# A change to a kernel

A Trainium2 kernel in Tile for eight cores. Each change is traced through the code before it is run; then its result is given, and at the end why.

## The inputs

From the reference program:

~~~python
kernel_name = 'mk_adaln_d1_jaxref_r8_cde214'
_drawn_inputs = setup_float32
def setup_float32(seed: int=0):
    np.random.seed(seed)
    _w = jnp.asarray
    def _L0_attn_setup():
        import math
        import jax, jax.numpy as jnp
        import numpy as np
        N_HEADS = 16
        D_EMBED = 128
        key = jax.random.key(0)
        ks = jax.random.split(key, 5)
        b, l, d = (2, 256, D_EMBED)
        return {'x': jax.random.normal(ks[0], (b, l, d), dtype=jnp.float32), 'w_in': jax.random.normal(ks[1], (3 * d, d), dtype=jnp.float32) * 0.02, 'b_in': jax.random.normal(ks[2], (3 * d,), dtype=jnp.float32) * 0.02, 'w_out': jax.random.normal(ks[3], (d, d), dtype=jnp.float32) * 0.02, 'b_out': jax.random.normal(ks[4], (d,), dtype=jnp.float32) * 0.02}
    _L0_attn_in = _L0_attn_setup()
    def _L0_ffn_setup():
        import jax, jax.numpy as jnp
        import numpy as np
        B, S, D, E, F = (2, 256, 128, 14, 256)
        key = jax.random.key(0)
        k = jax.random.split(key, 4)
        h = jax.random.normal(k[0], (B, S, D), dtype=jnp.float32)
        router_w = jax.random.normal(k[1], (D, E), dtype=jnp.float32) * 0.02
        w1 = jax.random.uniform(k[2], (E, D, F), dtype=jnp.float32, minval=-1.0, maxval=1.0) * float(np.sqrt(6.0 / D))
        w2 = jax.random.uniform(k[3], (E, F, D), dtype=jnp.float32, minval=-1.0, maxval=1.0) * float(np.sqrt(6.0 / F))
        b1 = jnp.zeros((E, F), dtype=jnp.float32)
        b2 = jnp.zeros((E, D), dtype=jnp.float32)
        return {'h': h, 'router_w': router_w, 'w1': w1, 'b1': b1, 'w2': w2, 'b2': b2}
    _L0_ffn_in = _L0_ffn_setup()
    _L0_c = _w((lambda *s: np.random.randn(*s).astype(np.float32) * 0.05)(32, 128))
    _L0_wmod = _w((lambda *s: np.random.randn(*s).astype(np.float32) * 0.05)(128, 6 * 128) * 128 ** (-0.5))
    _d = {'L0_attn_x': _L0_attn_in['x'], 'L0_attn_w_in': _L0_attn_in['w_in'], 'L0_attn_b_in': _L0_attn_in['b_in'], 'L0_attn_w_out': _L0_attn_in['w_out'], 'L0_attn_b_out': _L0_attn_in['b_out'], 'L0_ffn_router_w': _L0_ffn_in['router_w'], 'L0_ffn_w1': _L0_ffn_in['w1'], 'L0_ffn_b1': _L0_ffn_in['b1'], 'L0_ffn_w2': _L0_ffn_in['w2'], 'L0_ffn_b2': _L0_ffn_in['b2'], 'L0_c': _L0_c, 'L0_wmod': _L0_wmod}
    _x0 = _d['L0_attn_x']
    _d['L0_attn_x'] = jax.random.normal(jax.random.fold_in(jax.random.key(0), 1), (32, 256, 128), dtype=_x0.dtype)
    del _x0
    return _d
def setup_float32(seed=0):
    import zlib
    import numpy as np
    out = dict(_drawn_inputs(seed))
    spreads = {'L0_ffn_b1': (0.0, 2.0), 'L0_ffn_b2': (0.0, 2.0)}
    factors = {'L0_attn_w_in': 4.175, 'L0_attn_b_in': 8.0, 'L0_attn_w_out': 4.152, 'L0_attn_b_out': 8.0}
    for name, (base, spread) in spreads.items():
        noise = np.random.default_rng([zlib.crc32(name.encode()), seed]).standard_normal(out[name].shape)
        drawn = base * np.exp(spread * noise) if base else spread * noise
        out[name] = jnp.asarray(drawn.astype(out[name].dtype))
    for name, factor in factors.items():
        out[name] = (out[name] * factor).astype(out[name].dtype)
    return out
def setup_inputs():
    return {k: jnp.asarray(v).astype(jnp.bfloat16) for k, v in setup_float32(0).items()}
~~~

## The kernel

This version passes the check below.

~~~python
from concourse import bass, mybir
F32 = mybir.dt.float32
BF16 = mybir.dt.bfloat16
FP16 = mybir.dt.float16
I32 = mybir.dt.int32
ALU = mybir.AluOpType
ACT = mybir.ActivationFunctionType
AX = mybir.AxisListType
ET = mybir.EngineType
NB = 4
E = 14
CAP = 48
S = E * CAP
KP = 112
KT = S // KP
W2 = 2 * CAP
CH = [(0, 5), (5, 10), (10, 14)]
MISS = 8192.0
ROUNDS = -(-256 // CAP)
PLAN = """
0V 2V 1V W W W 6P W 18A 5P W W 7P W 4P W W 8P 13P 73V 64T 3A 14P 17A 70V 65T 77V 72V 66T 71V 9P 76V 74V 30T 75V
19V 20V 11P 67V 15P 32T 16P 78A 21V 12P 31A 140V 131T 79V 23T 139V 22T 144V 33T 80V 133T 10P 143V 27V 81P 83A
84V 119T W 24V 34V W 134A 82P 25V 28V 91T 137V 35T 48P 26V 138V 92A 87T 41P 37V W 40V 36V 88A 42P 50T 141V 142V
38V 43P 44T 29V 145A 39V 68T 55V 135T 45A 49P 53V 69T 146V 46T 56V 54V 93T 147V 57V 89T 47A 51T 148P 97V 107A
58T 95V 85T 106A 149P 86T 96V 98V 59A 52A 132T 99V 150P 100V 136T 102V 101V 154T 60V 151P 103A 186T 90T 155A 94T
152T 104V 153T 112V 105V 158T 113V 110P 109A 157T 156T 114V 61T W 159A 108P 115V W 162V W 116V 173A 111P 163V
160T 117V 161T 167V W 166V 174A 118V 164V 120T 165V 121T W 122V W 168V W 169V 123V W 62V W 170A 204V W W 206V
205T 210V 207T 171V 212V 211T 179V 63A 172V 209A 124V 213T 180V 175P 178V 198T 181V 208A 176P 215V W W 177P 214A
W 182V 238T 183V 192A 199A 184V 222T 193P 185V 239A 194V 187T 219P 236T 223A 189V 218V 229T 190V 237A 216V 224T
125A 263V 230A 265V 264T 217P 257V 225A 266T 259V 258T 191V 126V 195V 127V 260T 196V 200T 220P 128V 262A 261V
231T 268A 129V 240T 197V 130V 267A 226T 241V 221P 232A 242V 289T 227V 201A 284T 228V 290A 282T 273V 285A 274V
270P 291T 271V 283A 233T 292A 286T 235V 269P 275T 234V 288V 250T 276A 287V 243T 252V 277T 251V 272P 244V 293T
245V 278A 188T 246T 295V 279T 294V 202V 247T 203V 280V 253T X 249V 248V 255V 296T 281V 254T 297A 298V 303T 256V
299T 304A 305V 300T 306T 302V 307T 301V 309V 308V
"""
BANKS = [
    3, 2, 3, 4, 3, 3, 6, 4, 4, 3, 6, 0, 1, 2, 6, 4, 6, 2, 5, 0, 6, 4, 4, 3, 1, 3, 0, 6, 2, 0, 5, 0, 0, 5, 5, 2, 3,
    3, 5, 4, 3, 3, 5, 5, 5, 6, 3, 1, 1, 2, 2, 2, 3, 2, 1, 1, 5, 1, 1, 2, 2,
]
def input_shard_spec():
    cores = ("core_a", "core_b", "hbm")
    return {"L0_attn_x": (cores, None, None), "L0_c": (cores, None)}
def kernel(tc, ins, outs):
    nc = tc.nc
    V, A, P, T = nc.vector, nc.scalar, nc.gpsimd, nc.tensor
    out = outs[0]
    x_d, c_d, wmod_d = ins["L0_attn_x"], ins["L0_c"], ins["L0_wmod"]
    w_in_d, b_in_d = ins["L0_attn_w_in"], ins["L0_attn_b_in"]
    w_out_d, b_out_d = ins["L0_attn_w_out"], ins["L0_attn_b_out"]
    rw_d, w1_d, b1_d = ins["L0_ffn_router_w"], ins["L0_ffn_w1"], ins["L0_ffn_b1"]
    w2_d, b2_d = ins["L0_ffn_w2"], ins["L0_ffn_b2"]
    with (
        tc.sbuf_pool(name="const", bufs=1) as cp,
        tc.psum_pool(name="banks", bufs=1) as pp,
    ):
        phys = [pp.tile([128, 512], F32, name=f"bank{i}") for i in range(8)]
        made = [0]
        def bank(dt=F32):
            p = phys[BANKS[made[0]] if made[0] < len(BANKS) else made[0] % 7]
            made[0] += 1
            return p[:] if dt == F32 else p[:].bitcast(dt)
        def sb(shape, dt, name):
            return cp.tile(shape, dt, name=name)
        ops = []
        def op(**variants):
            ops.append(variants)
        ct = sb([128, NB], BF16, "ct")
        x_sb = sb([128, NB, 256], BF16, "x_sb")
        wmod = sb([128, 768], BF16, "wmod")
        wout = sb([128, 128], BF16, "wout")
        win = sb([128, 3, 128], BF16, "win")
        binc = sb([128, 3], BF16, "binc")
        bout = sb([128, 1], BF16, "bout")
        rw = sb([128, E], BF16, "rw")
        w1 = sb([128, E, 128, 2], BF16, "w1")
        w2 = sb([128, E, 2, 128], BF16, "w2")
        b1 = sb([128, 256], BF16, "b1")
        b2 = sb([E, 128], BF16, "b2")
        def load_x(h):
            nc.sync.dma_start(
                out=x_sb[:, 2 * h : 2 * h + 2, :].rearrange("p b (j d) -> p b j d", j=2),
                in_=x_d[2 * h : 2 * h + 2].rearrange("b (p j) d -> p b j d", j=2),
            )
        nc.sync.dma_start(out=ct[:], in_=c_d[:, :].rearrange("b d -> d b"))
        load_x(0)
        nc.sync.dma_start(out=wmod[:], in_=wmod_d[:, :])
        nc.sync.dma_start(out=wout[:], in_=w_out_d[:, :])
        nc.sync.dma_start(out=win[:], in_=w_in_d[:, :].rearrange("(k p) d -> p k d", p=128))
        load_x(1)
        nc.sync.dma_start(out=binc[:], in_=b_in_d[:].rearrange("(k p) -> p k", p=128))
        nc.sync.dma_start(out=bout[:], in_=b_out_d[:].rearrange("(p o) -> p o", o=1))
        nc.sync.dma_start(out=rw[:], in_=rw_d[:, :])
        V.memset(b1[:], 0.0)
        nc.sync.dma_start(out=b1[0:E], in_=b1_d[:, :])
        nc.sync.dma_start(out=b2[:], in_=b2_d[:, :])
        for lo, hi in CH:
            nc.sync.dma_start(
                out=w1[:, lo:hi].rearrange("d e f i -> d e (f i)"), in_=w1_d[lo:hi].rearrange("e d f -> d e f"))
            nc.sync.dma_start(
                out=w2[:, lo:hi].rearrange("f e i d -> f e (i d)"),
                in_=w2_d[lo:hi].rearrange("e (f i) d -> f e (i d)", i=2))
        ones = sb([128, 128], BF16, "ones")
        onesf = sb([128, 128], F32, "onesf")
        eps = sb([128, 1], F32, "eps")
        warm = sb([128, 3], F32, "warm")
        ident = sb([128, 128], BF16, "ident")
        identf = sb([128, 128], F32, "identf")
        identh = sb([128, 128], FP16, "identh")
        cen = sb([128, 128], F32, "cen")
        pick = sb([128, 3, 16, 8], BF16, "pick")
        rwf = sb([128, E], F32, "rwf")
        desc = sb([128, E], F32, "desc")
        base = sb([1, E], BF16, "base")
        upper = sb([128, 128], BF16, "upper")
        iota_s = sb([128, S], FP16, "iota_s")
        iota_p = sb([128, KT], F32, "iota_p")
        op(V=lambda: V.memset(ones[:], 1.0))
        op(V=lambda: V.memset(onesf[:], 1.0))
        op(V=lambda: V.memset(eps[:], 1e-5))
        op(A=lambda: A.activation(warm[:, 0:1], onesf[:, 0:1], ACT.Tanh))
        def diagonal(t, src):
            return P.affine_select(t[:], src[:], [[1, 128]], ALU.is_equal, 0.0, base=0, channel_multiplier=-1)
        op(P=lambda: diagonal(ident, ones))
        for k in range(3):
            op(P=lambda k=k: P.affine_select(
                pick[:, k], ones[:].rearrange("p (h i) -> p h i", h=16),
                [[24, 16], [1, 8]], ALU.is_equal, 0.0, base=16 - 128 * k, channel_multiplier=-1))
        op(P=lambda: diagonal(identf, onesf))
        op(P=lambda: P.tensor_scalar(cen[:], identf[:], -1.0 / 128, None, ALU.add))
        op(P=lambda: P.tensor_copy(rwf[:], rw[:]))
        def iota(t, step, n, first, chan):
            return P.iota(t[:], [[step, n]], base=first, channel_multiplier=chan, allow_small_or_imprecise_dtypes=True)
        op(P=lambda: iota(desc, -1, E, E, 0))
        op(P=lambda: iota(base, CAP, E, 0, 0))
        op(P=lambda: P.affine_select(upper[:], ones[:], [[1, 128]], ALU.is_gt, 0.0, base=0, channel_multiplier=-1))
        op(P=lambda: iota(iota_s, 1, S, 0, 0))
        op(P=lambda: iota(iota_p, KP, KT, 0, 1))
        op(P=lambda: P.tensor_copy(identh[:], identf[:]))
        SA, CA1, SB, CB1 = range(4)
        th = sb([128, NB], F32, "th")
        hilo = sb([128, 2, NB], BF16, "hilo")
        sc = sb([128, NB], F32, "sc")
        op(A=lambda: A.activation(th[:], ct[:], ACT.Tanh, scale=0.5))
        op(A=lambda: A.activation(warm[:, 1:2], onesf[:, 0:1], ACT.Sqrt))
        op(V=lambda: V.scalar_tensor_tensor(hilo[:, 0, :], th[:], 1.0, ct[:], ALU.add, ALU.mult))
        op(V=lambda: V.scalar_tensor_tensor(sc[:], th[:], 1.0, ct[:], ALU.add, ALU.mult))
        op(V=lambda: V.tensor_tensor(hilo[:, 1, :], sc[:], hilo[:, 0, :], ALU.subtract))
        pm = [bank(), bank()]
        def mod_matmul(n, blk):
            o = pm[n > 1][:, n * NB : (n + 1) * NB]
            lhs = wmod[:, blk * 128 : (blk + 1) * 128]
            return [T.matmul(o, lhs, hilo[:, i, :], start=(i == 0), stop=(i == 1)) for i in range(2)]
        op(T=lambda: mod_matmul(0, 2) + mod_matmul(1, 5))
        op(T=lambda: mod_matmul(2, 0) + mod_matmul(3, 1) + mod_matmul(4, 3) + mod_matmul(5, 4))
        g2 = pm[0][:, 0 : 2 * NB]
        sgn = sb([128, 2 * NB], F32, "sgn")
        mag = sb([128, 2 * NB], F32, "mag")
        hg = sb([128, 2 * NB], F32, "hg")
        gb = sb([128, NB], F32, "gb")
        mod = sb([128, 4, NB], F32, "mod")
        op(V=lambda: V.tensor_scalar(sgn[:], g2, 0.0, 0.5, ALU.is_ge, ALU.subtract))
        op(V=lambda: V.tensor_tensor(mag[:], g2, sgn[:], ALU.mult))
        op(V=lambda: V.scalar_tensor_tensor(hg[:], mag[:], 0.25, sgn[:], ALU.max, ALU.mult))
        op(V=lambda: V.tensor_scalar(mod[:].rearrange("p k b -> p (k b)"), pm[1][:, 2 * NB : 6 * NB], 0.5, None,
                                     ALU.mult))
        op(V=lambda: V.tensor_scalar(mod[:, 1:4:2], mod[:, 1:4:2], 1.0, None, ALU.add))
        op(V=lambda: V.tensor_scalar(gb[:], hg[:, NB : 2 * NB], 2.0, None, ALU.mult))
        wot = sb([128, 128], BF16, "wot")
        wv = sb([128, 129], BF16, "wv")
        gmat = sb([128, 128], BF16, "gmat")
        kcol = sb([128, 1], F32, "kcol")
        kcolb = sb([128, 1], BF16, "kcolb")
        kcoll = sb([128, 1], BF16, "kcoll")
        diag = sb([128, NB, 128], BF16, "diag")
        wb = sb([128, NB, 128], BF16, "wb")
        pwt, pv, pgg = bank(BF16), bank(), bank()
        def copy(dst, src):
            op(A=lambda: A.copy(dst, src), V=lambda: V.tensor_copy(dst, src))
        def both(fn):
            op(V=lambda: fn(V), P=lambda: fn(P))
        def affine(dst, src, scale, bias):
            op(A=lambda: A.activation(dst, src, ACT.Identity, bias=bias, scale=scale),
               V=lambda: V.tensor_scalar(dst, src, scale, bias, ALU.mult, ALU.add))
        def affine3(dst, src, scale, bias):
            op(A=lambda: A.activation(dst, src, ACT.Identity, bias=bias, scale=scale),
               V=lambda: V.tensor_scalar(dst, src, scale, bias, ALU.mult, ALU.add),
               P=lambda: P.tensor_scalar(dst, src, scale, bias, ALU.mult, ALU.add))
        op(T=lambda: [T.transpose(pwt[:, 0:128], wout[:], ident[:])])
        copy(wot[:], pwt[:, 0:128])
        op(T=lambda: [T.matmul(pv[:, 0:128], pick[:, k].rearrange("p h i -> p (h i)"), win[:, k, :],
                               start=(k == 0), stop=False) for k in range(3)])
        op(T=lambda: [T.matmul(pv[:, 128:129], pick[:, k].rearrange("p h i -> p (h i)"), binc[:, k : k + 1],
                               start=False, stop=(k == 2)) for k in range(3)])
        copy(wv[:], pv[:, 0:129])
        op(T=lambda: [T.matmul(pgg[:, 0:129], wot[:], wv[:], start=True, stop=True)])
        copy(gmat[:], pgg[:, 0:128])
        op(V=lambda: V.tensor_tensor(kcol[:], pgg[:, 128:129], bout[:], ALU.add))
        op(V=lambda: V.tensor_copy(kcolb[:], kcol[:]))
        op(V=lambda: V.tensor_tensor(kcoll[:], kcol[:], kcolb[:], ALU.subtract))
        for b in range(NB):
            both(lambda e, b=b: e.tensor_scalar(diag[:, b], ident[:], hg[:, b : b + 1], 2.0, ALU.mult, ALU.mult))
        for h in range(2):
            pe = bank()
            op(T=lambda h=h, pe=pe: [T.matmul(
                pe[:, 0:256], gmat[:], diag[:, 2 * h : 2 * h + 2].rearrange("p b d -> p (b d)"),
                start=True, stop=True)])
            copy(wb[:, 2 * h : 2 * h + 2].rearrange("p b d -> p (b d)"), pe[:, 0:256])
        rwb = sb([128, 2, NB, E], F32, "rwb")
        rwt = sb([128, NB, E], F32, "rwt")
        gr = sb([128, NB, E], F32, "gr")
        rc2, gr2, wr2 = (sb([128, 2, NB, E], BF16, n) for n in ("rc2", "gr2", "wr2"))
        for k, row in enumerate((CB1, SB)):
            both(lambda e, k=k, row=row: e.tensor_tensor(
                rwb[:, k], rwf[:].unsqueeze(1).broadcast_to([128, NB, E]),
                mod[:, row].unsqueeze(2).broadcast_to([128, NB, E]), ALU.mult))
        prw, prt, pwr = bank()[:, 0 : NB * E], bank()[:, 0 : NB * E], bank()[:, 0 : NB * E]
        def be(ap):
            return ap.rearrange("p b e -> p (b e)")
        op(T=lambda: [T.matmul(prw, cen[:], be(rwb[:, 0]), start=True, stop=True)])
        op(T=lambda: [T.matmul(prt, onesf[:], be(rwb[:, 1]), start=True, stop=True)])
        copy(be(rwt[:]), prt)
        copy(be(rc2[:, 0]), prw)
        op(V=lambda: V.tensor_tensor(be(rc2[:, 1]), prw, be(rc2[:, 0]), ALU.subtract))
        ga2 = hg[:, 0:NB].unsqueeze(2).broadcast_to([128, NB, E])
        prw3 = prw.rearrange("p (b e) -> p b e", e=E)
        op(V=lambda: V.scalar_tensor_tensor(gr[:], prw3, 2.0, ga2, ALU.mult, ALU.mult))
        copy(gr2[:, 0], gr[:])
        op(V=lambda: V.tensor_tensor(gr2[:, 1], gr[:], gr2[:, 0], ALU.subtract))
        op(T=lambda: [T.matmul(pwr, gmat[:], be(gr2[:, k]), start=(k == 0), stop=(k == 1)) for k in range(2)])
        copy(be(wr2[:, 0]), pwr)
        op(V=lambda: V.tensor_tensor(be(wr2[:, 1]), pwr, be(wr2[:, 0]), ALU.subtract))
        b2g = sb([128, NB, E], F32, "b2g")
        pb2 = bank(BF16)
        op(T=lambda: [T.transpose(pb2[:, 0:E], b2[:], ident[0:E, 0:E])])
        op(V=lambda: V.tensor_tensor(b2g[:], pb2[:, 0:E].unsqueeze(1).broadcast_to([128, NB, E]),
                                     gb[:].unsqueeze(2).broadcast_to([128, NB, E]), ALU.mult))
        x1 = sb([128, NB * 2, 128], F32, "x1")
        xn2b = sb([128, NB * 2, 128], BF16, "xn2b")
        slots = sb([128, NB * 2], F32, "slots")
        m2 = sb([128, NB * 2], F32, "m2")
        slotb = sb([128, NB, 256], FP16, "slotb")
        wgt = sb([128, NB * 2], F32, "wgt")
        pcnt = phys[7][:, 256:512]
        def norm_stats(tag, src):
            st, mv = sb([128, 4, 6], F32, tag + "s"), sb([128, 4, 2], F32, tag + "m")
            r, nm = sb([128, 4], F32, tag + "r"), sb([128, 4], F32, tag + "n")
            for t in range(4):
                op(V=lambda t=t: V.bn_stats(st[:, t], src(t)))
            for t in range(4):
                op(V=lambda t=t: V.bn_aggr(mv[:, t], st[:, t]))
            op(A=lambda: A.activation(r[:], mv[:, :, 1], ACT.Sqrt, bias=eps[:]))
            op(V=lambda: V.reciprocal(r[:], r[:]))
            op(V=lambda: V.scalar_tensor_tensor(nm[:], mv[:, :, 0], -1.0, r[:], ALU.mult, ALU.mult))
            return r, nm
        def attention(h):
            xs = x_sb[:, 2 * h : 2 * h + 2].rearrange("p b (j d) -> p (b j) d", j=2)
            xn = sb([128, 4, 128], BF16, f"xn{h}")
            ht = sb([128, 2, 256], BF16, f"ht{h}")
            px, pxt, pts = [bank(), bank()], bank(BF16), [bank(BF16), bank(BF16)]
            xt = sb([128, 4, 128], BF16, f"xt{h}")
            pl = bank()[:, 0 : 4 * E].rearrange("p (t e) -> p t e", e=E)
            for g in range(2):
                op(T=lambda g=g: [T.matmul(px[g][:, 0:256], ident[:], x_sb[:, 2 * h + g], start=True, stop=False)])
            op(T=lambda: [T.transpose(pxt[:, t * 128 : (t + 1) * 128], xs[:, t], ident[:]) for t in range(4)])
            copy(xt[:].rearrange("p t d -> p (t d)"), pxt[:, 0:512])
            for g in range(2):
                op(T=lambda g=g: [T.matmul(
                    px[g][:, 0:256].rearrange("p (j d) -> p j d", j=2), kcolb[:].broadcast_to([128, 128]),
                    diag[:, 2 * h + g].unsqueeze(1).broadcast_to([128, 2, 128]), start=False, stop=False)])
            r, nm = norm_stats(f"l1{h}", lambda t: xs[:, t])
            for t in range(4):
                affine3(xn[:, t], xs[:, t], r[:, t : t + 1], nm[:, t : t + 1])
            pair = slice(2 * h, 2 * h + 2)
            op(T=lambda: [T.matmul(pl.rearrange("p (g j) e -> p g j e", g=2), kk[:].broadcast_to([128, 128]),
                                   gr2[:, m, pair].unsqueeze(2).broadcast_to([128, 2, 2, E]),
                                   start=(n == 0), stop=False)
                          for n, (kk, m) in enumerate(((kcolb, 0), (kcoll, 0), (kcolb, 1)))])
            op(T=lambda: [T.matmul(pl[:, t], xt[:, t], rc2[:, m, 2 * h + t // 2], start=False, stop=False)
                          for t in range(4) for m in range(2)])
            for g in range(2):
                b = 2 * h + g
                op(T=lambda g=g: [T.transpose(pts[g][:, j * 128 : (j + 1) * 128], xn[:, 2 * g + j], ident[:])
                                  for j in range(2)])
                affine(ht[:, g], pts[g][:, 0:256], mod[:, CA1, b : b + 1], mod[:, SA, b : b + 1])
                op(T=lambda g=g, b=b: [
                    T.matmul(px[g][:, j * 128 : (j + 1) * 128], ht[:, g, j * 128 : (j + 1) * 128],
                             wb[:, b], start=False, stop=(j == 1)) for j in range(2)])
                op(T=lambda g=g, b=b: [
                    T.matmul(pl[:, t], ht[:, g, (t % 2) * 128 : (t % 2 + 1) * 128], wr2[:, m, b],
                             start=False, stop=(t == 3 and m == 1)) for t in range(2 * g, 2 * g + 2) for m in range(2)])
            return px, pl
        def route(h, px, pl):
            r, nm = norm_stats(f"l2{h}", lambda t: px[t // 2][:, (t % 2) * 128 : (t % 2 + 1) * 128])
            for g in range(2):
                copy(x1[:, 4 * h + 2 * g : 4 * h + 2 * g + 2].rearrange("p t d -> p (t d)"),
                     px[g][:, 0:256])
            for t in range(4):
                affine3(xn2b[:, 4 * h + t], x1[:, 4 * h + t], r[:, t : t + 1], nm[:, t : t + 1])
            lg, d = sb([128, 4, E], F32, f"lg{h}"), sb([128, 4, E], F32, f"d{h}")
            lh = sb([128, 4, E], F32, f"lh{h}")
            eq, rm = sb([128, 4, E], F32, f"eq{h}"), sb([128, 4, E], F32, f"rm{h}")
            mask = sb([128, 4, E], BF16, f"mask{h}")
            mx, slh = sb([128, 4], F32, f"mx{h}"), sb([128, 4], FP16, f"slh{h}")
            cols = slice(4 * h, 4 * h + 4)
            op(V=lambda: V.tensor_tensor(lg[:], pl, r[:].unsqueeze(2).broadcast_to([128, 4, E]), ALU.mult))
            op(V=lambda: V.tensor_tensor(
                lh[:].rearrange("p (g j) e -> p g j e", g=2), lg[:].rearrange("p (g j) e -> p g j e", g=2),
                rwt[:, 2 * h : 2 * h + 2].unsqueeze(2).broadcast_to([128, 2, 2, E]), ALU.add))
            op(V=lambda: V.tensor_reduce(mx[:], lh[:], AX.X, ALU.max))
            op(V=lambda: V.tensor_tensor(d[:], lh[:], mx[:].unsqueeze(2).broadcast_to([128, 4, E]), ALU.subtract))
            dsc = desc[:].unsqueeze(1).broadcast_to([128, 4, E])
            op(V=lambda: V.scalar_tensor_tensor(eq[:], d[:], 0.0, dsc, ALU.is_ge, ALU.mult))
            op(V=lambda: V.tensor_reduce(m2[:, cols], eq[:], AX.X, ALU.max))
            op(V=lambda: V.tensor_tensor(mask[:], dsc, m2[:, cols].unsqueeze(2).broadcast_to([128, 4, E]),
                                         ALU.is_equal))
            pr = bank()[:, 0 : 4 * E].rearrange("p (t e) -> p t e", e=E)
            op(T=lambda: [T.matmul(pr, ones[0:1, :], base[:].unsqueeze(1).broadcast_to([1, 4, E]),
                                   start=True, stop=False)])
            op(T=lambda: [T.matmul(pr, upper[:], mask[:], start=False, stop=False),
                          T.matmul(pr[:, 1:4:2], ones[:], mask[:, 0:4:2], start=False, stop=True)])
            op(T=lambda: [T.matmul(pcnt[:, (2 * h) * E : (2 * h + 2) * E].rearrange("p (g e) -> p g e", g=2),
                                   ones[:], mask[:, j:4:2], start=(j == 0), stop=(j == 1)) for j in range(2)])
            op(V=lambda: V.tensor_tensor(rm[:], pr, mask[:], ALU.mult))
            op(V=lambda: V.tensor_reduce(slots[:, cols], rm[:], AX.X, ALU.add))
            both(lambda e: e.tensor_copy(slh[:], slots[:, cols]))
            td, den = sb([128, 4, E], F32, f"td{h}"), sb([128, 4, E], F32, f"den{h}")
            inv, ex = sb([128, 4, E], F32, f"inv{h}"), sb([128, 4, E], F32, f"ex{h}")
            wsum = sb([128, 4], F32, f"wsum{h}")
            op(A=lambda: A.activation(td[:], d[:], ACT.Tanh, scale=0.5))
            both(lambda e: e.tensor_scalar(den[:], td[:], -1.0, 1.0, ALU.mult, ALU.add))
            op(V=lambda: V.reciprocal(inv[:], den[:]))
            op(V=lambda: V.scalar_tensor_tensor(ex[:], td[:], 1.0, inv[:], ALU.add, ALU.mult))
            op(V=lambda: V.tensor_reduce(wsum[:], ex[:], AX.X, ALU.add))
            op(V=lambda: V.reciprocal(wgt[:, cols], wsum[:]))
            return slh
        def slot_rows(slh, dst):
            n = dst.shape[1] // 128
            pq = bank()
            op(T=lambda: [T.matmul(pq[:, t * 128 : (t + 1) * 128], slh[:, t : t + 1].broadcast_to([128, 128]),
                                   identh[:], start=True, stop=True) for t in range(n)])
            copy(dst, pq[:, 0 : n * 128])
        def experts(groups, rows, tag, finish):
            ng = len(groups)
            w = ng * CAP
            xg = sb([128, E, ng, CAP], BF16, f"xg{tag}")
            yt = sb([128, ng, E, CAP], BF16, f"yt{tag}")
            for g, (xin, slot, cb1, sbias, gbc, b2c) in enumerate(groups):
                pg = [bank(), bank()]
                for j in range(2):
                    oh = sb([128, S], BF16, f"oh{tag}{g}{j}")
                    both(lambda e, oh=oh, j=j, slot=slot: e.tensor_scalar(
                        oh[:], iota_s[:], slot[:, j : j + 1], None, ALU.is_equal))
                    op(T=lambda oh=oh, j=j, pg=pg, xin=xin: [
                        T.matmul(pg[i][:, 0 : S // 2], xin[:, j], oh[:, i * (S // 2) : (i + 1) * (S // 2)],
                                 start=(j == 0), stop=(j == 1)) for i in range(2)])
                for i in range(2):
                    affine(xg[:, 7 * i : 7 * i + 7, g], pg[i][:, 0 : S // 2].rearrange("p (e r) -> p e r", r=CAP),
                           cb1, sbias)
            ohts = []
            for k in range(KT):
                oht = sb([128, ng * 256], BF16, f"oht{tag}{k}")
                both(lambda e, oht=oht, k=k: e.tensor_scalar(
                    oht[0:KP], rows[0:KP], iota_p[0:KP, k : k + 1], None, ALU.is_equal))
                ohts.append(oht)
            for c, (lo, hi) in enumerate(CH):
                n = (hi - lo) * w
                gl = sb([128, 2, 5 * w], BF16, f"gl{tag}{c}")
                for i in range(2):
                    ph = bank()
                    def up(i=i, ph=ph, lo=lo, hi=hi, n=n):
                        done = [T.matmul(ph[:, 0:n], b1[:].rearrange("e (f i) -> e f i", i=2)[:, :, i],
                                         ident[:, lo:hi].unsqueeze(2).broadcast_to([128, hi - lo, w]),
                                         start=True, stop=False)]
                        return done + [
                            T.matmul(ph[:, (e - lo) * w : (e - lo + 1) * w], w1[:, e, :, i],
                                     xg[:, e].rearrange("p g r -> p (g r)"), start=False, stop=(e == hi - 1))
                            for e in range(lo, hi)]
                    op(T=up)
                    op(A=lambda i=i, ph=ph, gl=gl, n=n: A.activation(gl[:, i, 0:n], ph[:, 0:n], ACT.Gelu))
                pyt = bank()
                op(T=lambda pyt=pyt, gl=gl, lo=lo, hi=hi: [
                    T.matmul(pyt[:, (e - lo) * w : (e - lo + 1) * w], w2[:, e, i],
                             gl[:, i, (e - lo) * w : (e - lo + 1) * w], start=(i == 0), stop=(i == 1))
                    for e in range(lo, hi) for i in range(2)])
                pv4 = pyt[:, 0:n].rearrange("p (e g r) -> p e g r", g=ng, r=CAP)
                for g, (xin, slot, cb1, sbias, gbc, b2c) in enumerate(groups):
                    op(V=lambda g=g, pv4=pv4, lo=lo, hi=hi, gbc=gbc, b2c=b2c: V.scalar_tensor_tensor(
                        yt[:, g, lo:hi], pv4[:, :, g], gbc,
                        b2c[:, lo:hi].unsqueeze(2).broadcast_to([128, hi - lo, CAP]), ALU.mult, ALU.add))
            for g in range(ng):
                ptr = bank(BF16).rearrange("p (k d) -> p k d", d=128)
                ys = sb([128, KT, 128], BF16, f"ys{tag}{g}")
                yf = yt[:, g].rearrange("p e r -> p (e r)")
                op(T=lambda ptr=ptr, yf=yf: [
                    T.transpose(ptr[0:KP, k], yf[:, k * KP : (k + 1) * KP], ident[:]) for k in range(KT)])
                for k0, k1 in ((0, KT // 2), (KT // 2, KT)):
                    copy(ys[0:KP, k0:k1], ptr[0:KP, k0:k1])
                pcm = bank()
                for j in range(2):
                    op(T=lambda g=g, j=j, pcm=pcm, ys=ys: [
                        T.matmul(pcm[:, j * 128 : (j + 1) * 128],
                                 ohts[k][0:KP, g * 256 + j * 128 : g * 256 + (j + 1) * 128], ys[0:KP, k],
                                 start=(k == 0), stop=(k == KT - 1)) for k in range(KT)])
                for j in range(2):
                    finish(2 * g + j, pcm[:, j * 128 : (j + 1) * 128])
        every = [sb([128, 8, 256], BF16, f"every{b}") for b in range(NB)]
        x2 = [sb([128, 256], BF16, f"x2_{b}") for b in range(NB)]
        def output(t, src):
            dst = x2[t // 2][:, (t % 2) * 128 : (t % 2 + 1) * 128]
            op(V=lambda: V.scalar_tensor_tensor(dst, src, wgt[:, t : t + 1], x1[:, t], ALU.mult, ALU.add))
        op(A=lambda: A.activation(warm[:, 2:3], onesf[:, 0:1], ACT.Gelu))
        slhs = [route(h, *attention(h)) for h in range(2)]
        rows = [slotb[:, 2 * h : 2 * h + 2].rearrange("p b t -> p (b t)") for h in range(2)]
        for h in range(2):
            slot_rows(slhs[h], rows[h])
        over = sb([128, 1], I32, "over")
        most = sb([128, 1], F32, "most")
        op(V=lambda: V.tensor_reduce(most[:], pcnt[:, 0 : NB * E], AX.X, ALU.max))
        op(V=lambda: V.tensor_scalar(over[:], most[:], float(CAP), None, ALU.is_gt))
        for h in range(2):
            experts([(xn2b[:, 2 * b : 2 * b + 2], slots[:, 2 * b : 2 * b + 2], mod[:, CB1, b : b + 1], mod[:, SB, b : b + 1],
                      gb[:, b : b + 1], b2g[:, b]) for b in (2 * h, 2 * h + 1)], rows[h], f"_{h}",
                    lambda t, src, h=h: output(4 * h + t, src))
        def overflow():
            flag = nc.values_load(over[0:1, 0:1], min_val=0, max_val=1)
            with tc.If(flag > 0):
                cur, q = sb([128, NB * 2], F32, "cur"), sb([128, NB * 2], F32, "q")
                lowm, live = sb([128, NB * 2], F32, "lowm"), sb([128, NB * 2], F32, "live")
                xin, slot = sb([128, 2, 128], BF16, "xin"), sb([128, 2], F32, "slot")
                slot16, row = sb([128, 2], FP16, "slot16"), sb([128, 256], FP16, "row")
                cols, b2c = sb([128, 3], F32, "cols"), sb([128, E], F32, "b2c")
                sums, wg = sb([128, 2, 128], F32, "sums"), sb([128, 2], F32, "wg")
                V.tensor_copy(cur[:], slots[:])
                with tc.For_i(0, ROUNDS):
                    V.scalar_tensor_tensor(q[:], m2[:], float(CAP), cur[:], ALU.mult, ALU.add)
                    V.tensor_scalar(lowm[:], q[:], float(S), MISS, ALU.is_lt, ALU.mult)
                    V.tensor_scalar(live[:], q[:], float(S + CAP), MISS, ALU.is_ge, ALU.mult)
                    V.tensor_tensor(live[:], live[:], lowm[:], ALU.add)
                    V.tensor_tensor(live[:], live[:], cur[:], ALU.add)
                    V.tensor_scalar(cur[:], cur[:], -float(CAP), None, ALU.add)
                    with tc.For_i(0, NB) as b:
                        two = bass.ds(b * 2, 2)
                        V.tensor_copy(xin[:], xn2b[:, two])
                        V.tensor_copy(slot[:], live[:, two])
                        V.tensor_copy(slot16[:], live[:, two])
                        for n, src in enumerate((mod[:, CB1], mod[:, SB], gb[:])):
                            V.tensor_copy(cols[:, n : n + 1], src[:, bass.ds(b, 1)])
                        V.tensor_copy(b2c[:], b2g[:, bass.ds(b, 1)].rearrange("p o e -> p (o e)"))
                        V.tensor_copy(wg[:], wgt[:, two])
                        V.tensor_copy(sums[:], x1[:, two])
                        def add(t, src):
                            op(V=lambda: V.scalar_tensor_tensor(
                                sums[:, t], src, wg[:, t : t + 1], sums[:, t], ALU.mult, ALU.add))
                        start = len(ops)
                        slot_rows(slot16, row[:])
                        experts([(xin, slot, cols[:, 0:1], cols[:, 1:2], cols[:, 2:3], b2c)], row, "r", add)
                        for step in ops[start:]:
                            next(iter(step.values()))()
                        V.tensor_copy(x1[:, two], sums[:])
                V.memset(wgt[:], 0.0)
        def issue(steps):
            with tc.manual_schedule(engines={ET.PE, ET.Activation, ET.DVE, ET.Pool, ET.SP}):
                for step in steps:
                    if step == "W":
                        T.matmul(phys[7][:, 0:256], ones[:], onesf[:].bitcast(BF16), start=True, stop=True)
                    else:
                        ops[int(step[:-1])][step[-1]]()
        plan = PLAN.split()
        cut = plan.index("X")
        issue(plan[:cut])
        overflow()
        issue(plan[cut + 1 :])
        with tc.collective(replica_groups=[list(range(8))], shared_outs=[t[:] for t in every], sems=NB) as cc:
            for b in range(NB):
                inc = cc.remote_dma_broadcast_einops(
                    every[b][:], x2[b][:], remote_sem=cc.sems[b], repeat="R p f -> S p R f")
                cc.wait_inc(cc.sems[b], inc, acquire=[every[b][:]])
        ov = out.rearrange("(r b) (p j) d -> b p r (j d)", b=NB, j=2)
        for b in range(NB):
            nc.sync.dma_start(out=ov[b], in_=every[b][:])
~~~

## The check

Each version is built for the chip and then run in the instruction-level simulator with its race detector on. The run must end, and the outputs must be finite and agree with the reference within bounds. A version can fail by a data race, a semaphore race, a deadlock, NaN or inf, wrong values, a read of memory that it has not written, or a refusal by the build. The simulator fills memory that was never written with NaN and refuses most reads of bytes that still belong to an earlier tile. Tile gives a tile its slot at its first write; tiles of one tag take their slots in the order in which the code first writes them, while other ready work may be reordered; a deadlock over slots is found when the kernel is built.

## Change 1, to the kernel above

~~~diff
--- before.py
+++ after.py
@@ -1,4 +1,11 @@
 from concourse import bass, mybir
+from concourse.kernels.custom_comms.operand import DstId, remote_transfer
+from concourse.libnrt import (
+    TRN2_NUM_CORES_PER_NODE,
+    PhysicalAddress,
+    get_dma_mask_from_physical,
+    logical_to_physical_core_id,
+)
 F32 = mybir.dt.float32
 BF16 = mybir.dt.bfloat16
 FP16 = mybir.dt.float16
@@ -470,11 +477,21 @@
         issue(plan[:cut])
         overflow()
         issue(plan[cut + 1 :])
+        node = TRN2_NUM_CORES_PER_NODE
         with tc.collective(replica_groups=[list(range(8))], shared_outs=[t[:] for t in every], sems=NB) as cc:
-            for b in range(NB):
-                inc = cc.remote_dma_broadcast_einops(
-                    every[b][:], x2[b][:], remote_sem=cc.sems[b], repeat="R p f -> S p R f")
-                cc.wait_inc(cc.sems[b], inc, acquire=[every[b][:]])
+            for arm in tc.SwitchCoreId([ET.Pool], n=4 * node):
+                first = arm.logical - arm.logical % 8
+                chip = [logical_to_physical_core_id(first + r, arm.node_id_4, trn_type="TRN2") for r in range(8)]
+                rank = arm.logical % 8
+                masks = [get_dma_mask_from_physical(p, chip[0]) for p in chip]
+                to = PhysicalAddress.from_phys(chip[0])
+                for b in range(NB):
+                    cc.remote_dma_fused([remote_transfer(
+                        dst_ids=[DstId(rid=to.rid, pnc=to.pnc)], dma_engine_mask=masks[rank],
+                        remote_sem=cc.sems[b].sem, src=x2[b][:], dst=every[b][:, rank, :])])
+                if rank == 0:
+                    for b in range(NB):
+                        cc.wait_inc(cc.sems[b], sum(bin(m).count("1") for m in masks), acquire=[every[b][:]])
         ov = out.rearrange("(r b) (p j) d -> b p r (j d)", b=NB, j=2)
         for b in range(NB):
             nc.sync.dma_start(out=ov[b], in_=every[b][:])
~~~

### Trace

1. The diff, hunk by hunk.
   - The first hunk adds imports: `DstId`, `remote_transfer`, and the core-id helpers.
   - The second hunk adds `node`, keeps `tc.collective(...)` with `shared_outs` = the four `every` tiles and `sems=NB`, and removes the loop of `remote_dma_broadcast_einops` plus `wait_inc`.
   - In its place stands a Pool switch over `4 * node` arms. Each arm computes `first`, `chip`, `rank`, `masks` and `to`, issues four `remote_dma_fused` calls from `x2[b]` to `every[b][:, rank, :]`, and runs four `wait_inc` calls only under `if rank == 0`.
   - The output view `ov` and its four `nc.sync.dma_start` lines stay. No PSUM bank, pool tag or tile shape changes.

2. Names and operands. `node` has 16 chips of 8 cores by the Trainium skill's overview page. If the constant counts those cores it is 128, so `4 * node` is 512 arms, logical 0 to 511. Only the arm that matches the core runs. `src=x2[b][:]` is [128, 256] BF16 and `every[b][:, rank, :]` is [128, 256] BF16 inside [128, 8, 256], so the shapes agree and the transfer needs no cast. Both are SBUF, so no DMA touches PSUM. The signatures of the imported helpers are not printed, so nothing is concluded from them.

3. Indices by hand.
   - Logical 0: `first` = 0, `rank` = 0, `chip` = physical ids of logical 0..7.
   - Logical 3: `first` = 0, `rank` = 3, destination slice `every[b][:, 3, :]`.
   - Logical 7: `rank` = 7, slice 7, the last row of the size-8 dimension.
   - Logical 511: 511 % 8 = 7, `first` = 504, again slice 7.

   No index leaves the tile. The eight senders use eight different slices, so on one destination no two writes overlap.

4. Who is the destination? `to = PhysicalAddress.from_phys(chip[0])` does not depend on `rank`, and `dst_ids=[DstId(rid=to.rid, pnc=to.pnc)]` has one entry. In all eight arms of a chip the destination is therefore the core of logical id `first`. Rank 0 sends to itself, rank 3 to rank 0, rank 7 to rank 0. The removed call had `repeat="R p f -> S p R f"`, a broadcast that filled slices R on every destination S. The new loop has no counterpart of S.

5. Semaphore count on rank 0. Each sender passes `dma_engine_mask=masks[rank]`, and the wait is for `sum(bin(m).count("1") for m in masks)`. If a transfer adds one per engine in its mask, the sum over eight senders is exactly the total for `cc.sems[b]`, and the wait passes only after all eight have landed. How many increments a fused transfer posts is not shown. Each `b` has its own semaphore, so increments for b = 0 cannot satisfy the wait for b = 3. This fits the DMA page of the Trainium skill, which warns about transfers in flight sharing one semaphore when a wait can pass on a partial count; here the wait is for the full total only.

6. Can a core hang? Ranks 1..7 run no `wait_inc`, and their `cc.sems` receive no remote increments because every `remote_sem` increment goes with the destination. Rank 0 waits on increments that all eight arms issue without a `wait_inc` before them. No cycle appears in the printed lines.

7. Is the source ready? `x2[b]` is written by `output(t, src)` through the V operation for t = 2b and 2b + 1, both issued in the plan before the collective. The transfer names `src=x2[b][:]`, so Tile has the dependency by access history. Nothing rewrites `x2` afterwards, so a late read on the sender meets no later writer.

8. What do ranks 1..7 hold in `every`? The tiles are made by `sb([128, 8, 256], BF16, f"every{b}")`. A search for their writers finds no memset and no copy; the only writer is the remote transfer. By step 4 that writer addresses rank 0 alone. On rank 3, not even its own slice 3 is written locally, since its data goes to rank 0's slice 3. So all four `every` tiles, 8 * 256 * 2 = 4096 bytes per partition each, remain unwritten on seven cores.

9. Who reads them? `nc.sync.dma_start(out=ov[b], in_=every[b][:])` stands outside the switch and outside `if rank == 0`, so all eight cores issue it for b = 0..3. On rank 0 the bytes are complete after the acquire. On ranks 1..7 the source is memory never written, which the simulator filled with NaN, and the DMA carries that into `out`. The passing version gave each core the full output. The printed code has no output specification that limits the result to rank 0. Whether the comparison looks at every core's `out` is not printed.

10. Is there a race on those seven cores instead? No remote write ever arrives there, so the output DMA has no concurrent writer. On rank 0, `acquire=[every[b][:]]` names the bytes before the DMA reads them. That suspicion closes.

11. Weighing. The riskiest access is the unconditional output DMA. It is closed on rank 0 by `wait_inc` and open on ranks 1..7 under every schedule. The fault is at root a read of unwritten bytes. Since a plain DMA copy moves the fill along, it should surface as NaN in the outputs of the seven cores; a refusal at the read itself is the nearby alternative. A pass remains possible only if rank 0's output alone is judged. The forecast is NaN in an output.

Verdict before the run: it produces NaN or inf (chance of passing: 27 in 100).

### Result

The version read memory that it had not written, or went out of bounds.

~~~text
concourse.bass_interp.WorkerFailure: Worker process crashed during simulation: 2 (exit code 1), 3 (exit code 1), 4 (exit code 1), 5 (exit code 1)
Worker 2 raised RuntimeError: Attempt to read data for sbuf tensor every0_182 (id: 62) accessed memory that's uninitialized
(The other workers' errors are in this exception's `raised`, and on stderr.)
~~~

## Trying a fix

Steps 4, 8 and 9 found this fault. The message's `every0_182` is the `every[0]` tile of worker 2, which no send addresses, yet `every[b][:]` is read there. A repair must supply all eight slices on every core, because each core stores its own `out`.

~~~diff
--- before.py
+++ after.py
@@ -484,13 +484,14 @@
                 chip = [logical_to_physical_core_id(first + r, arm.node_id_4, trn_type="TRN2") for r in range(8)]
                 rank = arm.logical % 8
-                masks = [get_dma_mask_from_physical(p, chip[0]) for p in chip]
-                to = PhysicalAddress.from_phys(chip[0])
+                masks = [get_dma_mask_from_physical(p, chip[rank]) for p in chip]
                 for b in range(NB):
-                    cc.remote_dma_fused([remote_transfer(
-                        dst_ids=[DstId(rid=to.rid, pnc=to.pnc)], dma_engine_mask=masks[rank],
-                        remote_sem=cc.sems[b].sem, src=x2[b][:], dst=every[b][:, rank, :])])
-                if rank == 0:
-                    for b in range(NB):
-                        cc.wait_inc(cc.sems[b], sum(bin(m).count("1") for m in masks), acquire=[every[b][:]])
+                    for p in chip:
+                        to = PhysicalAddress.from_phys(p)
+                        cc.remote_dma_fused([remote_transfer(
+                            dst_ids=[DstId(rid=to.rid, pnc=to.pnc)],
+                            dma_engine_mask=get_dma_mask_from_physical(chip[rank], p),
+                            remote_sem=cc.sems[b].sem, src=x2[b][:], dst=every[b][:, rank, :])])
+                for b in range(NB):
+                    cc.wait_inc(cc.sems[b], sum(bin(m).count("1") for m in masks), acquire=[every[b][:]])
         ov = out.rearrange("(r b) (p j) d -> b p r (j d)", b=NB, j=2)
         for b in range(NB):
~~~

Each core now receives eight disjoint slices per `every[b]` and waits for the engine counts of its eight incoming masks before the output DMA. The new risk is the count: the mask helper's rule for other pairs is unseen, and a wrong total would race or hang. Sends per arm rise from 4 to 32, which may meet a limit in the build. The index and shape arithmetic is unchanged, so a pass is somewhat more likely than not. Chance of passing: 62 in 100.

The patched version passed the check.

The run confirms that sending to all eight cores of `chip` cures the fault; it was not run on a chip. The patch keeps the switch, fused sends and mask count, but gives up the push to one core. The try's "A repair must supply all eight slices on every core" is too strong: confining the reads to rank 0 would also avoid unwritten bytes. Its "each core stores its own `out`" is a guess; sharing is not printed.

## Why change 1 failed

Here `cc.wait_inc` holds no engine; it makes this core's later reads and writes of the acquired buffers wait. Where arms announce different totals, the join pads the smaller ones, so on ranks 1 to 7 the read goes ahead with nothing delivered and the simulator refuses it. Before the change, the broadcast with `repeat="R p f -> S p R f"` filled the slices on every core.

On a chip, not run, ranks 1 to 7 would copy leftover SBUF bytes to `out`. Whether that spoils the result depends on whether `out` is shared or judged per core, which is not printed.

The trace in hindsight. The forecast named the right cause but the wrong first symptom. Steps 4, 8 and 9 decided it. Step 9's "the DMA carries that into `out`" and step 11's "it should surface as NaN in the outputs of the seven cores" are false: the simulator refused the read first. Step 11 did name that refusal, as the alternative. Its "A pass remains possible only if rank 0's output alone is judged" leaves open a pass that could not come: the refused read ends the run whichever `out` is judged. Step 6 rightly found no hang, but did not consider that the join's padding lets the read on ranks 1 to 7 through.

Step 9's doubt about which `out` is judged stays open, since the patched version fills `every` on all eight cores. Step 5 left the increments per fused transfer open; the patched version waits for a mask sum of the same form and passes. Step 2's 512 rests on an assumed constant. The figure of 4096 bytes holds, 8 * 256 * 2.

To carry over. When a broadcast to all cores becomes a push to one core, list every later reader of the destination buffer and check that each runs only on a core where a send or a local write has filled the bytes that it reads. In this simulator, expect a read of unwritten SBUF to be refused at the DMA itself, before NaN reaches an output.
